# A change to a kernel

A Trainium2 kernel in raw Bass. Each change is traced through the code before it is run; then its result is given, and at the end why.

## The inputs

From the reference program:

~~~python
kernel_name = 'mk_gnn_preln_d4_gnn_r16_18b6f2'
~~~

The reference program's inputs, by name, type and shape:

~~~text
x: float32 [3125, 128]
src: int32 [100000]
dst: int32 [100000]
edge_attr_16: float32 [100000, 16]
edge_type_8: int32 [100000]
edge_weight: float32 [100000]
L0_gnn_W: float32 [128, 128]
L0_gnn_att_src: float32 [8, 16]
L0_gnn_att_dst: float32 [8, 16]
L0_gnn_bias: float32 [128]
L0_gnn_gamma: float32 [128]
L0_gnn_beta: float32 [128]
L1_gnn_comp1: float32 [8, 8]
L1_gnn_V1: float32 [8, 128, 128]
L1_gnn_bias1: float32 [128]
L1_gnn_comp2: float32 [8, 8]
L1_gnn_V2: float32 [8, 128, 128]
L1_gnn_bias2: float32 [128]
L2_gnn_Wq: float32 [128, 512]
L2_gnn_bq: float32 [512]
L2_gnn_Wk: float32 [128, 512]
L2_gnn_bk: float32 [512]
L2_gnn_Wv: float32 [128, 512]
L2_gnn_bv: float32 [512]
L2_gnn_Wskip: float32 [128, 128]
L2_gnn_bskip: float32 [128]
L2_gnn_Wbeta: float32 [384]
L2_gnn_gn_weight: float32 [128]
L2_gnn_gn_bias: float32 [128]
L2_gnn_gn_mean_scale: float32 [128]
L3_gnn_ee_w1: float32 [16, 128]
L3_gnn_ee_b1: float32 [128]
L3_gnn_ee_g1: float32 [128]
L3_gnn_ee_bb1: float32 [128]
L3_gnn_ee_w2: float32 [128, 128]
L3_gnn_ee_b2: float32 [128]
L3_gnn_mlp_w1: float32 [128, 128]
L3_gnn_mlp_b1: float32 [128]
L3_gnn_mlp_g1: float32 [128]
L3_gnn_mlp_bb1: float32 [128]
L3_gnn_mlp_w2: float32 [128, 128]
L3_gnn_mlp_b2: float32 [128]
L3_gnn_mlp_g2: float32 [128]
L3_gnn_mlp_bb2: float32 [128]
~~~

## The kernel

This version passes the check below. Parts that the changes do not touch are left out, as marked.

~~~python
import functools
from contextlib import ExitStack
import concourse.bass as bass
from concourse import mybir
F32 = mybir.dt.float32
I32 = mybir.dt.int32
ALU = mybir.AluOpType
ACT = mybir.ActivationFunctionType
AX_X = mybir.AxisListType.X
P = 128
N = 3125
E = 100000
# ... lines 13 to 19 left out
K = 2 * SS
SETS = K // 8
# ... lines 22 to 37 left out
NW = NT * D
ARENA = 30720
def build(nc, t, out):
    ctx = ExitStack()
    with ctx:
# ... lines 43 to 45 left out
        def sem(name):
            stage_sems.append(nc.alloc_semaphore(name=name))
            return stage_sems[-1]
# ... lines 49 to 64 left out
        drel = sb("drel", [P, K])
# ... lines 66 to 72 left out
        ident = sb("ident", [P, P])
        ones = sb("ones", [P, P])
        lastmask = sb("lastmask", [P, P])
        iota_row = sb("iota_row", [P, P])
# ... lines 77 to 79 left out
        PS = ctx.enter_context(nc.psum_tensor("PS", [P, 4096], F32))
# ... lines 81 to 97 left out
        edge_sum = dram("edge_sum", [P, NW])
# ... lines 99 to 105 left out
        def v3(ap, n=D):
            return ap.rearrange("p (t f) -> p t f", f=n)
        def bc_in(ap, n):
            return ap.unsqueeze(len(ap.shape)).to_broadcast(list(ap.shape) + [n])
        def bc_mid(ap, n):
            return ap.unsqueeze(1).to_broadcast([ap.shape[0], n, ap.shape[1]])
        def bcast_load(eng, dst, src):
            return eng.dma_start(dst, src.partition_broadcast(P))
# ... lines 114 to 123 left out
        class Chain:
            def __init__(self, name, eng):
                self.sem, self.n, self.eng = sem(name), 0, eng
            def __call__(self, ins):
# ... lines 128 to 133 stand in the diff
            return dram_ap[(NT - 1) * P:N, :]
        GROUPS = [(4 * g, min(4 * g + 4, NT)) for g in range(7)]
        def stage_norm(name, table=False, then=None, beside=None):
# ... lines 137 to 140 left out
            sq, es = A[:, N0 + 128:N0 + 128 + NW], A[:, N0 + 128 + NW:N0 + 128 + 2 * NW]
            with nc.Block() as block:
                if table:
                    @block.sync
                    def _(sp):
# ... lines 146 to 148 left out
                        for g, (a, b) in enumerate(GROUPS):
                            sp.wait_ge(s_h, g + 1)
                            sp.dma_start(rows[:, a:b, :], v3(H[:, a * D:b * D])).then_inc(s_o, 16)
# ... lines 152 to 161 left out
                def _(dve):
# ... lines 163 to 165 left out
                    ch(dve.tensor_reduce(mu, v3(X[:]), AX_X, ALU.add))
                    ch(dve.tensor_scalar(mu, mu, 1.0 / D, None, ALU.mult))
                    for a, b in GROUPS:
                        dve.tensor_tensor(v3(H[:, a * D:b * D]), v3(X[:, a * D:b * D]), bc_in(mu[:, a:b], D),
                                          ALU.subtract).then_inc(s_cen, 1)
                    for g, (a, b) in enumerate(GROUPS):
                        dve.wait_ge(s_sq, g + 1)
                        ins = dve.tensor_reduce(var[:, a:b], v3(sq[:, a * D:b * D]), AX_X, ALU.add)
# ... lines 174 to 179 left out
                    for a, b in GROUPS:
                        ins = dve.scalar_tensor_tensor(v3(H[:, a * D:b * D]), v3(H[:, a * D:b * D]), 0.0,
                                                       bc_in(std[:, a:b], D), ALU.max, ALU.mult)
# ... lines 183 to 236 left out
        def stage_begin():
            s_x, s_row, s_zero = sem("s_x"), sem("s_row"), sem("s_zero")
            s_iota, s_const, s_key, s_keyb = sem("s_iota"), sem("s_const"), sem("s_key"), sem("s_keyb")
# ... lines 240 to 268 left out
            with nc.Block() as block:
                @block.sync
                def _(sp):
                    sp.dma_start(last_i, t["dst"][:, SUPER - 1:SUPER].rearrange("s o -> o s"),
                                 allow_slow_non_contiguous=True).then_inc(s_row, 16)
                    sp.wait_ge(s_zero, 1)
                    sp.dma_start(v3(X[:, 0:(NT - 1) * D]), node_view(t["x"], True)).then_inc(s_x, 16)
                    sp.dma_start(X[0:NLAST, (NT - 1) * D:NW], node_view(t["x"], False)).then_inc(s_x, 16)
# ... lines 277 to 300 left out
                def _(pool):
# ... lines 302 to 304 left out
                    nc.gpsimd.iota(j_i, [[JB, 4]], base=0, channel_multiplier=1).then_inc(s_iota, 1)
# ... lines 306 to 319 left out
                    nc.gpsimd.tensor_tensor(v3(dsts), tab[:, :, 0:D], bc_mid(adb, NT), ALU.mult).then_inc(s_ad, 1)
                @block.scalar
                def _(act):
# ... lines 323 to 330 left out
                    for g, (a, b) in enumerate(GROUPS):
                        act.wait_ge(s_mm, g + 1)
                        nc.scalar.copy(tab[:, a:b, 0:D], v3(PS[:, a * D:b * D])).then_inc(s_ev, 1)
# ... lines 334 to 336 left out
                def _(dve):
                    ch = Chain("c_setup", dve)
                    dve.memset(X[:, (NT - 1) * D:NW], 0.0).then_inc(s_zero, 1)
                    dve.memset(ones[:], 1.0).then_inc(s_const, 1)
                    dve.wait_ge(s_iota, 1)
# ... lines 342 to 347 left out
                    dve.wait_ge(s_row, 16)
# ... lines 349 to 370 left out
                    for g, (a, b) in enumerate(GROUPS):
                        dve.wait_ge(s_sq, g + 1)
                        ins = dve.tensor_reduce(lvar[:, a:b], v3(sq[:, a * D:b * D]), AX_X, ALU.add)
# ... lines 374 to 377 left out
                    for a, b in GROUPS:
                        dve.scalar_tensor_tensor(v3(H[:, a * D:b * D]), v3(H[:, a * D:b * D]), 0.0,
                                                 bc_in(std[:, a:b], D), ALU.max, ALU.mult).then_inc(s_h, 1)
# ... lines 381 to 390 left out
                    ch(dve.tensor_tensor(v3(srcs), tab[:, :, 0:D], bc_mid(asb, NT), ALU.mult))
                    dve.tensor_reduce(tab[:, :, D:D + 8], srcs.rearrange("p (t h c) -> p t h c", t=NT, c=16), AX_X,
                                      ALU.add).then_inc(s_st, 1)
                    for i, dst in enumerate((drel, idx_src, wgt)):
                        for g in range(2):
                            dve.wait_ge(s_tp, 2 * i + g + 1)
                            bank = (2 * i + g) * 512
                            o = dst[:].rearrange("p (j g) -> p g j", g=2)[:, g, :]
# ... lines 399 to 403 left out
                def _(pe):
# ... lines 405 to 411 left out
                    for i, src in enumerate((sl[0], sl[1], raw[2])):
                        for g in range(2):
                            pe.wait_ge(s_ev, min(2 * i + g + 1, 7))
                            for b in range(4):
                                o = (2 * i + g) * 512 + b * JB
                                ins = nc.tensor.transpose(PS[:, o:o + JB],
                                                          src[0:JB, b * SUPER + g * P:b * SUPER + (g + 1) * P],
                                                          ident[0:JB, 0:JB])
                            ins.then_inc(s_tp, 1)
            return ad
        QUERY_M = att[:, 5128:5640], att[:, 5640:5644], att[:, 5644:5648], att[0:4, 5648:5649]
        EDGE_W = [A[:, 30104 + D * i:30104 + D * (i + 1)] for i in range(3)]
# ... lines 424 to 429 stand in the diff
            o += RG * 1024
            Y = [A[:, o + 8 * WY * i:o + 8 * WY * (i + 1)].rearrange("p (k f) -> p k f", f=WY) for i in range(2)]
# ... lines 432 to 434 left out
            M, MW = ([att[:, 2048 * j + 1024 * i:2048 * j + 1024 * (i + 1)] for i in range(2)] for j in range(2))
            pos, need = HT[0:1, 0:SS].bitcast(I32), HT[0:1, SS:SS + SETS].bitcast(I32)
            turns = PlainTurns("s2_pl", plain, 1560)
# ... lines 438 to 441 left out
            m_done, w_done, sum_done, add_done, z_done, r_done, s_ones, s_pos, s_ew = (
                sem("s2_" + x) for x in ("m", "w", "s", "a", "z", "r", "one", "pos", "ew"))
            with nc.Block() as block:
                @block.sync
                def _(sp):
# ... lines 447 to 451 left out
                    for s in range(SETS):
# ... lines 453 to 463 left out
                def _(pool):
                    pool.sem_inc(landed, plain.GROUPS)
                    for g in range(plain.GROUPS, GROUPS_N):
                        if g >= RG:
                            pool.wait_ge(sum_done, 4 * (g - RG + 7))
# ... lines 469 to 481 left out
                def _(act):
                    ahead.scalar(act)
                    turns.scalar(act)
                    ahead.scalar_last(act)
                    for s in range(SETS):
                        act.wait_ge(z_done, s + 1)
                        if s >= 2:
                            act.wait_ge(sum_done, 4 * (s - 1))
# ... lines 490 to 494 left out
                        act.wait_ge(m_done, s + 1)
                        for k in range(8):
                            ins = nc.scalar.activation(MW[s % 2][:, k * P:(k + 1) * P], M[s % 2][:, k * P:(k + 1) * P],
# ... lines 498 to 500 left out
                def _(pe):
# ... lines 502 to 514 left out
                    turns.tensor(pe)
                    ahead.tensor_last(pe)
                    features(0)
                    pe.wait_ge(s_pos, 3)
                    pe.wait_ge(turns.s_row, plain.BLOCKS)
                    for s in range(SETS):
                        if s + 1 < SETS:
# ... lines 522 to 524 left out
                        pe.wait_ge(r_done, s + 1)
                        pe.wait_ge(w_done, s + 1)
                        pe.wait_ge(landed, groups)
                        if s == 0:
                            pe.wait_ge(ahead.s_b7e, 4)
                        for u, e in enumerate(at):
                            if s:
                                pe.wait_ge(add_done, 2 * (4 * s + u - 3))
                            b = u * 512
                            for g in range(2):
# ... lines 535 to 537 left out
                            for g in range(2):
                                k = 2 * u + g
                                ins = nc.tensor.matmul(PS[:, b + D:b + W], M[s % 2][:, k * P:(k + 1) * P],
                                                       Y[s % 2][:, k, :], start=(g == 0), stop=(g == 1))
                            ins.then_inc(sum_done, 1)
                @block.vector
                def _(dve):
                    ch = Chain("s2_c", dve)
                    turns.masks(dve)
# ... lines 547 to 550 left out
                    needed_groups(dve, need, s_pos)
                    dve.tensor_scalar(pos, estep[:], 4 * RG - 1, None, ALU.bitwise_and).then_inc(s_pos, 1)
                    ch(dve.memset(ACC, 0.0))
                    ahead.vector(dve)
                    turns.vector(dve)
# ... lines 556 to 566 stand in the diff
                            onehots(s + 1)
                        if s == 24:
                            dve.wait_ge(s_ew, 48)
                            dve.tensor_tensor(v3(X[:]), v3(X[:]), bc_mid(EDGE_W[2], NT), ALU.add)
                        tiles = load_tiles(mybir.EngineType.DVE, ntile, s * 4, NT - 1)
                        for u, n in enumerate(tiles):
                            ss = 4 * s + u
                            dve.wait_ge(sum_done, ss + 1)
                            for v, (lo, hi) in enumerate(((0, W // 2), (W // 2, W))):
                                if ss or v:
                                    dve.wait_ge(add_done, 2 * ss + v)
                                a = ACC[:, bass.ds(n * W + lo, hi - lo)]
                                dve.tensor_tensor(a, a, PS[:, u * 512 + lo:u * 512 + hi], ALU.add).then_inc(add_done, 1)
            return ACC
        def stage_gat(ad, aside):
# ... lines 582 to 588 stand in the diff
            DB = [A[:, o + 1024 * i:o + 1024 * (i + 1)] for i in range(2)]
            MT = [A[:, o + 2048 + 1024 * i:o + 3072 + 1024 * i] for i in range(2)]
            M = [A[:, o + 4096 + 1024 * i:o + 5120 + 1024 * i] for i in range(2)]
# ... lines 592 to 613 left out
            NS, QUADS = 4, SETS // 8
# ... lines 615 to 617 left out
            BANK = PS[:, 2048:2560]
            quad_src = src_rows.rearrange("(m u v) e -> m u v e", u=4, v=8)
            s_src = [sem(f"f_src{q}") for q in range(2)]
            dist_done, sel_act, sel_dve, pick_done, rows_done, turned, freed, made, s_ws, s_keep = (
                sem("f_" + x) for x in ("dist", "sela", "seld", "pick", "rows", "turned", "freed", "made", "ws", "keep"))
            kf, kl, cont = (HT[0:2, K * i:K * (i + 1)] for i in range(3))
            link, back = A[0:2, 28800:28800 + K], A[0:2, 29632:29632 + K]
            full = [sem(f"f_g{q}") for q in range(RG)]
            s_db = [sem(f"f_db{q}") for q in range(2)]
            s_kd = [sem(f"f_kd{q}") for q in range(2)]
            (mt_done, s_ab, mm_done, read_done, e_done, t1_done, x_done, mask_done, f_done, t2_done, r_done, d_ready,
             fx_done, pq_ready, t3_done, p_done, d_done, t4_done, ex_done, scale_done, m_done, y_done, sum_done,
             add_done, copy_done, s_row, w_done) = (sem("f_" + x) for x in (
# ... lines 631 to 641 left out
            def act_chunks(s):
                return [NA * (q - 1) + ACT_TILES.index(c) for q, c in chunks(s) if c in ACT_TILES] if s < SETS else []
            def flag(c):
                return kf[:, 32 * c:32 * c + 1]
            def step_of(s):
                return (s // 4 - 1, s % 4) if 4 <= s < SETS + 4 else (None, None)
            with nc.Block() as block:
                @block.sync
                def _(sp):
# ... lines 651 to 663 left out
                    sp.dma_start(kf, slots[:, 0:1].rearrange("c o -> o c").to_broadcast([2, K]),
                                 allow_slow_non_contiguous=True).then_inc(s_row, 16)
                    sp.dma_start(kl, slots[:, P - 1:P].rearrange("c o -> o c").to_broadcast([2, K]),
                                 allow_slow_non_contiguous=True).then_inc(s_row, 16)
                    sp.dma_start(r0, drel_rows.rearrange("(c j) e -> c (j e)", j=16)[:, 0:1].rearrange("c o -> o c")
                                 .to_broadcast([2, CH]), allow_slow_non_contiguous=True).then_inc(s_row, 16)
                    load_key(0)
                    load_key(1)
                    sp.dma_start(tab_h.rearrange("(t p) f -> p t f", p=P), v3(H[:])).then_inc(s_keep, 16)
# ... lines 673 to 676 left out
                    for s in range(2, SETS):
# ... lines 678 to 690 left out
                    sp.dma_start(v3(X[:, 0:(NT - 1) * D]), node_view(t["x"], True)).then_inc(s_keep, 16)
                    sp.dma_start(X[0:NLAST, (NT - 1) * D:NW], node_view(t["x"], False)).then_inc(s_keep, 16)
                    sp.dma_start(v3(H[:]), tab_h.rearrange("(t p) f -> p t f", p=P)).then_inc(s_keep, 16)
# ... lines 694 to 706 left out
                def _(act):
                    def onehots(s):
                        act.wait_ge(s_db[s % 2], 16 * (s // 2 + 1))
                        if s >= 2:
                            act.wait_ge(mm_done, s - 1)
                        nc.scalar.activation(MT[s % 2], DB[s % 2], ACT.Abs, bias=pidx[:, 0:1], scale=-1.0
                                             ).then_inc(s_ab, 1)
                        act.wait_ge(s_ab, s + 1)
                        nc.scalar.activation(MT[s % 2], MT[s % 2], ACT.Relu, bias=ones[:, 0:1], scale=-1.0
                                             ).then_inc(mt_done, 1)
                    def copy_weights(s):
                        act.wait_ge(ex_done, s // 4 + 1)
                        if s >= 2:
                            act.wait_ge(sum_done, 4 * (s - 1))
# ... lines 721 to 737 left out
                    def rows_out(q):
                        act.wait_ge(pick_done, NT * q)
                        nc.scalar.copy(ROWS_T, BANK).then_inc(rows_done, 1)
                    def rows_back(q):
                        act.wait_ge(turned, q)
                        nc.scalar.copy(ROWS_T, BANK).then_inc(freed, 1)
# ... lines 744 to 750 left out
                    onehots(0)
                    for s in range(SETS + LAG):
                        if s + 1 < SETS:
                            onehots(s + 1)
                        if s >= LAG:
                            copy_weights(s - LAG)
                        if s % 8 == 7 and s < SETS - 8:
                            rows_out(s // 8 + 1)
                        c, b = step_of(s)
                        if b == 0:
# ... lines 761 to 763 left out
                            nc.scalar.copy(XS, B7[:, 128:384]).then_inc(x_done, 1)
                        elif b == 2:
                            act.wait_ge(d_ready, c + 1)
                            nc.scalar.activation(fx, dd, ACT.Exp, scale=flag(c)).then_inc(fx_done, 1)
                        elif b == 3:
                            act.wait_ge(t4_done, c + 1)
                            if c >= 2:
                                act.wait_ge(y_done, 4 * (c - 1))
                            nc.scalar.activation(EXP[c % 2], B7[:, 128:384], ACT.Exp).then_inc(w_done, 1)
                            if c >= 2:
                                act.wait_ge(copy_done, 4 * (c - 1))
                            nc.scalar.activation(EX[c % 2], B7[:, 128:384], ACT.Exp).then_inc(ex_done, 1)
# ... lines 776 to 782 left out
                        if s % 8 == 7 and s < SETS - 8:
                            rows_back(s // 8 + 1)
                        if s + 2 < SETS and picked(s + 2):
                            row_in(s + 2)
                @block.vector
# ... lines 788 to 793 stand in the diff
                        ch(dve.memset(cont[:, 0:1], -BIG))
                        ch(dve.tensor_tensor(cont[:, 1:K], kf[:, 1:K], kl[:, 0:K - 1], ALU.not_equal))
# ... lines 796 to 809 left out
                        ch(dve.tensor_copy(delta, ident[0:2, 0:2]))
                    def masks(c):
# ... lines 812 to 814 left out
                        ch(dve.tensor_tensor(r, bc_mid(k[:, 1:P], 2), bc_mid(k[:, 0:P - 1], 2), ALU.not_equal))
# ... lines 816 to 824 left out
                    def chain(c):
# ... lines 826 to 829 left out
                        dve.tensor_copy(l3[:, :, 1:33], bc_mid(link[:, sl], 4))
                        dve.tensor_copy(b3, bc_mid(back[:, sl], 4))
                        dve.tensor_scalar(OH, iota_row[0:2, :], r0[:, c:c + 1], None, ALU.is_equal)
                        dve.wait_ge(t2_done, c + 1)
                        dve.tensor_copy(t3[:, :, 1:33], B7[0:2, 256:384].rearrange("p (h j) -> p h j", j=32))
                        ch(dve.tensor_copy(F32_, B7[0:2, 128:256]))
# ... lines 836 to 838 left out
                        ch(dve.tensor_tensor(p3, r3[:, :, 0:32], bc_mid(cont[:, sl], 4), ALU.add))
                        dve.tensor_tensor(q3[:, :, 0:31], rb3[:, :, 1:32], bc_mid(cont[:, 32 * c + 1:32 * c + 32], 4),
# ... lines 841 to 844 left out
                        dve.scalar_tensor_tensor(BD.rearrange("p (g h) -> p g h", g=2), bc_mid(fx, 2), -1.0,
                                                 bc_in(delta, 4), ALU.add, ALU.mult).then_inc(pq_ready, 1)
                    def maxima(c):
                        dve.wait_ge(t3_done, c + 1)
                        dve.tensor_copy(f8, B7[:, 136:144])
                        ch(dve.tensor_copy(pq, B7[:, 128:132]))
# ... lines 851 to 859 left out
                    def rescale(c):
# ... lines 861 to 863 left out
                        ch(dve.scalar_tensor_tensor(a, bc_in(f8, 17), 1.0, a, ALU.add, ALU.mult))
                    def add_up(s):
# ... lines 866 to 868 left out
                        for u, n in enumerate(tiles):
                            ss = 4 * s + u
                            dve.wait_ge(sum_done, ss + 1)
                            dve.wait_ge(add_done, ss + 1)
                            a, b = ACC[:, bass.ds(n * W, W)], (ss % RS) * 512
                            dve.tensor_tensor(a, a, PS[:, b:b + W], ALU.add).then_inc(add_done, 1)
# ... lines 875 to 884 stand in the diff
                        w = EXP[c % 2].rearrange("p (h j) -> p j h", j=32)[:, 8 * q:8 * q + 8, :]
                        g = G[:, (s % RG) * 1088:(s % RG + 1) * 1088].rearrange("p (k f) -> p k f", f=136)
                        dve.tensor_tensor(Y[s % 2][:, :, :, 0:16],
                                          g[:, :, 0:D].rearrange("p k (h c) -> p k h c", h=8), bc_in(w, 16), ALU.mult
                                          ).then_inc(y_done, 1)
                    def select(q, c):
# ... lines 891 to 895 left out
                        dve.tensor_scalar(SEL[i % NS], SRC[q % 2], node[:, c:c + 1], None, ALU.is_equal
                                          ).then_inc(sel_dve, 1)
                    def scores(s):
# ... lines 899 to 915 left out
                        dve.tensor_tensor(e3, B7[:, 0:64].rearrange("p (k h) -> p k h", h=8), g[:, :, D:D + 8], ALU.add
# ... lines 917 to 921 left out
                    for s in range(SETS + LAG + 1):
# ... lines 923 to 927 left out
                        if LAG <= s < SETS + LAG:
# ... lines 929 to 931 left out
                        if s < SETS:
# ... lines 933 to 939 left out
                def _(pe):
# ... lines 941 to 952 left out
                    def softmax_step(s):
# ... lines 954 to 964 left out
                        elif b == 1:
# ... lines 966 to 968 left out
                            nc.tensor.transpose(B7[0:2, 256:384], s3[:, :, P - 1], ident[:]).then_inc(t2_done, 1)
                        elif b == 2:
# ... lines 971 to 973 left out
                            nc.tensor.matmul(B7[:, 136:144], OH, BD, start=True, stop=True).then_inc(t3_done, 1)
                        else:
                            pe.wait_ge(d_done, c + 1)
                            for g in range(2):
                                ins = nc.tensor.transpose(B7[:, 128 + 128 * g:256 + 128 * g],
                                                          DX[:, 128 * g:128 * (g + 1)], ident[:])
                            ins.then_inc(t4_done, 1)
                    def sums(s, half):
                        for u in range(2 * half, 2 * half + 2):
# ... lines 983 to 986 left out
                            for g in range(2):
                                k = 2 * u + g
                                ins = nc.tensor.matmul(PS[:, b:b + W], M[s % 2][:, k * P:(k + 1) * P],
                                                       Y[s % 2][:, k, :, :].rearrange("p h c -> p (h c)"),
                                                       start=(g == 0), stop=(g == 1))
                            ins.then_inc(sum_done, 1)
                    def pick(q, c):
# ... lines 994 to 1000 left out
                        nc.tensor.matmul(BANK, X[:, c * D:(c + 1) * D], SEL[i % NS], start=(c == 0), stop=(c == NT - 1)
                                         ).then_inc(pick_done, 1)
                    def turn(q):
                        pe.wait_ge(rows_done, q)
                        for u in range(4):
                            ins = nc.tensor.transpose(BANK[:, u * P:(u + 1) * P], ROWS_T[:, u * P:(u + 1) * P], ident[:])
                        ins.then_inc(turned, 1)
                    for s in range(SETS + LAG):
                        if s < SETS:
                            score_products(s)
                        if s >= SETS and step_of(s)[1] is not None:
# ... lines 1012 to 1016 left out
                        if s < SETS and step_of(s)[1] is not None:
# ... lines 1018 to 1020 left out
                        if s < SETS:
# ... lines 1022 to 1026 left out
        def stage_sum(name, table, bias, aside, plan, plain):
            RG, RM, GROUPS_N = plain.RG, 4, -(-ST // 4)
            G = A[:, 0:RG * 1024]
            M = [att[:, 1024 * i:1024 * (i + 1)] for i in range(RM)]
            pos = HT[0:1, 2368:2368 + SS].bitcast(I32)
            first = A[:, 30208:30720]
            turns = PlainTurns(name + "_pl", plain, 0)
            full = plain.full
            stage_sems.extend(full)
            s_first, s_pos, m_done, sum_done = (sem(name + x) for x in ("_first", "_pos", "_m", "_s"))
            with nc.Block() as block:
                @block.sync
                def _(sp):
                    sp.dma_start(v3(first), bias.unsqueeze(0).unsqueeze(0).to_broadcast([P, 4, D])).then_inc(s_first, 16)
                    aside.loads(sp)
                    aside.stores(sp)
                @block.scalar
                def _(act):
                    turns.scalar(act)
# ... lines 1046 to 1048 left out
                def _(pool):
                    for g in range(plain.GROUPS, GROUPS_N):
                        if g >= RG:
                            pool.wait_ge(sum_done, g - RG + 7)
# ... lines 1053 to 1059 left out
                def _(dve):
                    parts = aside.vector(dve)
                    parts.update(plan.vector(dve))
                    dve.tensor_scalar(pos, estep[:], 4 * RG - 1, None, ALU.bitwise_and).then_inc(s_pos, 1)
                    turns.masks(dve)
                    for s in range(SETS):
                        if s in parts:
                            parts[s]()
                        if s == RM:
                            turns.vector(dve)
                        m = M[s % RM]
                        if s >= RM:
                            dve.wait_ge(sum_done, s - RM + 1)
                        for k in range(8):
                            c = s * 8 + k
                            ins = dve.tensor_scalar(m[:, k * P:(k + 1) * P], iota_row[:], drel[:, c:c + 1],
                                                    wgt[:, c:c + 1], ALU.is_equal, ALU.mult)
                        ins.then_inc(m_done, 1)
                @block.tensor
                def _(pe):
                    parts = aside.tensor(pe)
                    turns.tensor(pe)
                    pe.wait_ge(s_first, 16)
                    for b in range(7):
                        nc.tensor.matmul(PS[:, b * 512:(b + 1) * 512], ident[:], first, start=True, stop=True)
                    pe.wait_ge(s_pos, 1)
                    for s in range(SETS):
# ... lines 1087 to 1090 left out
                        pe.wait_ge(m_done, s + 1)
                        if s < plain.GROUPS:
                            pe.wait_ge(turns.s_row, 8 * (s + 1))
                        elif s < GROUPS_N:
                            pe.wait_ge(full[s % RG], 128 * (s // RG) + 16 * min(8, 2 * ST - 8 * s))
                        for u, (n, e) in enumerate(zip(tiles, at)):
                            acc = PS[:, bass.ds(n * D, D)]
                            for g in range(2):
                                k = 2 * u + g
                                ins = nc.tensor.matmul(acc, M[s % RM][:, k * P:(k + 1) * P],
                                                       G[:, bass.ds(e * (2 * D) + g * D, D)],
                                                       start=False, stop=True, skip_group_check=True)
                        ins.then_inc(sum_done, 1)
        def stage_last_sum(name, table):
            RG, RM, NS, GROUPS_N, QUADS = 16, 4, 8, -(-ST // 4), ST // 16
# ... lines 1106 to 1109 left out
            SRC = [A[:, o + 512 * i:o + 512 * (i + 1)].bitcast(I32) for i in range(2)]
            o += 1024
# ... lines 1112 to 1124 stand in the diff
            def gathers(g):
                return 7 if g < 4 * QUADS else min(8, 2 * ST - 8 * g)
# ... lines 1127 to 1129 left out
            with nc.Block() as block:
# ... lines 1131 to 1140 left out
                def _(pool):
                    for g in range(GROUPS_N):
                        if g >= RG:
                            pool.wait_ge(sum_done, g - RG + 7)
# ... lines 1145 to 1151 left out
                def _(act):
# ... lines 1153 to 1167 left out
                    def rows_out(q):
                        act.wait_ge(pick_done, NT * (q + 1))
                        nc.scalar.copy(ROWS_T, BANK).then_inc(rows_done, 1)
                    def rows_in(q):
                        act.wait_ge(turn_done, q + 1)
                        if 4 * q >= RG:
                            act.wait_ge(sum_done, 4 * q + 3 - RG + 7)
                        o = (4 * q % RG) * 1024
                        nc.scalar.copy(G[:, o:o + 4096].rearrange("p (g k) -> p g k", g=4)[:, :, 7 * D:8 * D], v3(BANK)
# ... lines 1177 to 1185 left out
                        if j >= NA + 4 and (j - 4) % NA == 0:
                            rows_in((j - 4) // NA - 1)
# ... lines 1188 to 1193 stand in the diff
                        if c == DVE_TILES[0]:
                            dve.wait_ge(s_src[q % 2], 16 * (q // 2 + 1))
                        if i >= NS:
                            dve.wait_ge(pick_done, i - NS + 1)
                        dve.tensor_scalar(SEL[i % NS], SRC[q % 2], node[:, c:c + 1], None, ALU.is_equal
# ... lines 1199 to 1201 left out
                    for s in range(SETS):
                        for q, c in chunks(s):
                            if c in DVE_TILES:
                                select(q, c)
# ... lines 1206 to 1215 stand in the diff
                        i = NT * q + c
                        if c in DVE_TILES:
# ... lines 1218 to 1222 left out
                        nc.tensor.matmul(BANK, H[:, c * D:(c + 1) * D], SEL[i % NS], start=(c == 0),
                                         stop=(c == NT - 1)).then_inc(pick_done, 1)
                    def turn(q):
                        pe.wait_ge(rows_done, q + 1)
                        for u in range(4):
# ... lines 1228 to 1235 stand in the diff
                    pe.wait_ge(s_pos, 1)
                    for s in range(SETS):
# ... lines 1238 to 1243 left out
                        pe.wait_ge(m_done, s + 1)
# ... lines 1245 to 1248 left out
                        for u, (n, e) in enumerate(zip(tiles, at)):
                            acc = PS[:, bass.ds(n * D, D)]
                            for g in range(2):
                                k = 2 * u + g
                                ins = nc.tensor.matmul(acc, M[s % RM][:, k * P:(k + 1) * P],
                                                       G[:, bass.ds(e * (2 * D) + g * D, D)],
                                                       start=False, stop=True, skip_group_check=True)
                        ins.then_inc(sum_done, 1)
        def bn_vector(dve, ch, Z, gamma, beta, v, mean_scale=None, by_group=None):
# ... lines 1258 to 1263 left out
            for a, b in GROUPS:
                dve.tensor_tensor(v3(Z[:, a * D:b * D]), v3(Z[:, a * D:b * D]), bc_mid(mean, b - a), ALU.subtract
# ... lines 1266 to 1272 left out
            ch(dve.tensor_tensor(v3(Z), v3(Z), bc_mid(std, NT), ALU.mult))
            if by_group is None:
                ch(dve.tensor_tensor(v3(Z), v3(Z), bc_mid(beta, NT), ALU.add))
                return
            for a, b in GROUPS:
                z = v3(Z[:, a * D:b * D])
                dve.tensor_tensor(z, z, bc_mid(beta, b - a), ALU.add).then_inc(by_group, 1)
# ... lines 1280 to 1292 left out
        def stage_gat_end(ACC):
# ... lines 1294 to 1300 left out
            with nc.Block() as block:
# ... lines 1302 to 1307 left out
                def _(dve):
# ... lines 1309 to 1316 left out
                    for a, b in GROUPS:
                        z = v3(Z[:, a * D:b * D])
                        dve.tensor_tensor(z, z, bc_mid(bias, b - a), ALU.add).then_inc(bn[0], 1)
# ... lines 1320 to 1329 left out
        class PlainRows:
# ... lines 1331 to 1338 left out
            def loads(self, sp):
                if self.load:
                    sp.dma_start(self.idx, t["src_t"][:, 0:self.BLOCKS]).then_inc(self.s_ix, 16)
            def store(self, sp, s_h):
                sp.wait_ge(s_h, 7)
                sp.dma_start(tab_x.rearrange("(t p) f -> p t f", p=P), v3(H[:])).then_inc(self.s_tab, 16)
# ... lines 1345 to 1353 left out
        class PlainTurns:
# ... lines 1355 to 1365 left out
            def tensor(self, pe):
                n = self.plain.BLOCKS
                def turn(b):
# ... lines 1369 to 1372 left out
                    nc.tensor.transpose(PS[:, o:o + P], self.row(b), ident[:]).then_inc(self.s_turn, 1)
# ... lines 1374 to 1387 left out
            def scalar(self, act):
# ... lines 1389 to 1397 left out
                for b in range(n):
                    if b + 1 < n:
                        turned(b + 1)
                    if b % 2:
                        act.wait_ge(self.s_z, b + 1)
                        if b >= 3:
                            act.wait_ge(self.s_row, b - 1)
# ... lines 1405 to 1408 left out
            def masks(self, dve):
                m3 = self.mask.rearrange("p (b r) -> p b r", r=R_REL)
                dve.tensor_tensor(m3, bc_in(self.plain.typ, R_REL), bc_mid(iota_row[:, 0:R_REL], self.plain.BLOCKS),
                                  ALU.is_equal).then_inc(self.s_mask, 1)
            def vector(self, dve):
                dve.wait_ge(self.s_mask, 1)
                for b in range(self.plain.BLOCKS):
# ... lines 1416 to 1418 left out
                    else:
                        dve.wait_ge(self.s_z, b + 1)
                        m = bc_in(self.mask[:, R_REL * b:R_REL * (b + 1)], D)
                        dve.tensor_tensor(v3(w), v3(PS[:, 0:1024]), m, ALU.mult).then_inc(self.s_t, 1)
# ... lines 1423 to 1427 left out
                    dve.tensor_tensor(self.row(b), w[:, 0:D], w[:, D:2 * D], ALU.add).then_inc(self.s_row, 1)
# ... lines 1429 to 1528 left out
        class EdgeSum:
            def __init__(self, name, ACC):
                self.s_t, self.s_te, self.s_mm, self.s_out, self.s_x, self.s_b, self.s_s = (
                    sem(name + x) for x in ("_t", "_te", "_mm", "_out", "_x", "_b", "_s"))
# ... lines 1533 to 1537 left out
            def vector(self, dve):
                dve.tensor_copy(self.degree, self.a3[:, :, 2 * D]).then_inc(self.s_b, 1)
                dve.tensor_tensor(v3(X[:]), self.a3[:, :, 0:D], v3(X[:]), ALU.add).then_inc(self.s_x, 1)
# ... lines 1541 to 1643 left out
        class Queries:
# ... lines 1645 to 1658 left out
            def sync(self, sp, s_h):
                sp.dma_start(npair, pair_n.rearrange("c p -> (c p)").unsqueeze(0)).then_inc(self.s_np, 16)
                sp.wait_ge(s_h, 7)
                sp.dma_start(tab_x.rearrange("(t p) f -> p t f", p=P), v3(H[:])).then_inc(self.s_tab, 16)
# ... lines 1663 to 1733 left out
        def stage_attention(pairs):
# ... lines 1735 to 1764 left out
            (s_nf, s_ct, s_hot, s_cp, s_cpe, s_one, s_nb, turn_done, xt_done, score_done, mask_done, t_done, d_done,
             p_done, f_done, back_done, pb_done, sum_done, acc_done) = (sem("a_" + x) for x in (
# ... lines 1767 to 1769 left out
            with nc.Block() as block:
# ... lines 1771 to 1789 left out
                def _(pool):
                    for g in range(pairs.AHEAD, NG):
                        if g >= RG:
                            pool.wait_ge(sum_done, 2 * (g - RG + 1))
                        pairs.gather(pool, g)
                @block.tensor
                def _(pe):
# ... lines 1797 to 1828 left out
                    def sums(g):
# ... lines 1830 to 1833 left out
                        for v in range(2):
# ... lines 1835 to 1840 left out
                            ins.then_inc(sum_done, 1)
# ... lines 1842 to 1851 left out
                def _(act):
# ... lines 1853 to 1862 left out
                    def move_back(g):
                        act.wait_ge(back_done, g + 1)
                        if g >= 2:
                            act.wait_ge(sum_done, 2 * (g - 1))
# ... lines 1867 to 1891 left out
                def _(dve):
# ... lines 1893 to 1904 left out
                    dve.tensor_scalar(hot, nf[0:TN, :], pidx[0:TN, 0:1], None, ALU.is_equal).then_inc(s_hot, 1)
# ... lines 1906 to 1937 left out
                    def add_up(g, u, n):
                        if u == 0:
                            dve.wait_ge(f_done, g + 1)
                        if u % 2 == 0:
                            dve.wait_ge(sum_done, 2 * g + u // 2 + 1)
# ... lines 1943 to 1958 left out
        def stage_transformer_end(ACC):
# ... lines 1960 to 1979 left out
            with nc.Block() as block:
# ... lines 1981 to 1997 left out
                def _(pe):
                    pe.wait_ge(s_ra, 1)
                    nc.tensor.transpose(PS[0:TN4, 1024:1024 + P], ra, ident[:]).then_inc(s_at, 1)
# ... lines 2001 to 2050 left out
                def _(dve):
# ... lines 2052 to 2057 left out
                    def normalise(g):
                        lo, hi = GROUPS[g]
                        z = a4[:, 4 * lo:4 * hi, 0:D]
                        dve.tensor_tensor(z, z, bc_in(rd[:, 4 * lo:4 * hi], D), ALU.mult).then_inc(s_zn, 1)
# ... lines 2062 to 2151 left out
        class PairRows:
# ... lines 2153 to 2164 left out
            def vector(self, dve):
# ... lines 2166 to 2168 left out
                dve.tensor_tensor(d3, i3, bc_in(pair_base[0:PB, :], P), ALU.subtract).then_inc(self.s_d, 1)
# ... lines 2170 to 2214 left out
        class EdgeStatistics:
# ... lines 2216 to 2239 left out
            def stores(self, sp):
                sp.wait_ge(self.s_row, 1)
# ... lines 2242 to 2274 left out
            def vector(self, dve):
# ... lines 2276 to 2293 left out
                def centre():
# ... lines 2295 to 2299 left out
                    dve.tensor_tensor(a3, a3, bc_mid(mean[0:EP, :], EQ), ALU.subtract).then_inc(self.s_cen, 1)
                def fold():
# ... lines 2302 to 2318 left out
                    dve.tensor_tensor(row, row, self.bb1[0:1, :], ALU.add).then_inc(self.s_row, 1)
                return {18: masks, 20: column_parts, 23: centre, 37: fold}
        def stage_mlp(Z):
# ... lines 2322 to 2334 left out
            with nc.Block() as block:
                @block.sync
                def _(sp):
# ... lines 2338 to 2343 left out
                    for i in range(3):
                        sp.wait_ge(s_out, 2 * i + 2)
                        sp.dma_start(rows[:, 8 * i:8 * i + 8, :], v3(Z[:, 8 * i * D:8 * (i + 1) * D])).then_inc(s_st, 16)
                    sp.wait_ge(s_out, 7)
                    sp.dma_start(node_view(out, False), Z[0:NLAST, (NT - 1) * D:NW]).then_inc(s_st, 16)
# ... lines 2349 to 2414 left out
        plain = PlainRows("p1", A[:, 29184:30208], 4, 0, True)
# ... lines 2416 to 2419 left out
        plain = PlainRows("p2", PLAIN_W, 3, PLAIN_AT, False)
# ... lines 2421 to 2471 left out
~~~

## The check

Each version is built for the chip and then run in the instruction-level simulator with its race detector on. The run must end, and the outputs must be finite and agree with the reference within bounds. A version can fail by a data race, a semaphore race, a deadlock, NaN or inf, wrong values, a read of memory that it has not written, or a refusal by the build. The simulator fills memory that was never written with NaN and refuses most reads of bytes that still belong to an earlier tile.

## Change 1, to the kernel above

~~~diff
--- before.py
+++ after.py
@@ -128,6 +128,8 @@
                 self.n += 1
                 ins.then_inc(self.sem, 1)
                 self.eng.wait_ge(self.sem, self.n)
+        def onehot_set(dve, dst, iota_ps, s):
+            return dve.tensor_tensor(v3(dst), bc_mid(iota_ps, 8), bc_in(drel[:, 8 * s:8 * s + 8], P), ALU.is_equal)
         def node_view(dram_ap, full):
             if full:
                 return dram_ap[0:(NT - 1) * P, :].rearrange("(t p) f -> p t f", p=P)
@@ -424,6 +426,7 @@
         PLAIN_AT, PLAIN_W = 6432, A[:, 29000:30024]
         def stage_edges(table, edge_w, ahead, plain):
             RG, GROUPS_N, W, WY = plain.RG, -(-ST // 4), 2 * D + 1, D + 1
+            IOTA = PS[:, 3 * 512 + 384:4 * 512]
             ACC = A[:, 0:NT * W]
             o = PLAIN_AT
             G = A[:, o:o + RG * 1024]
@@ -556,11 +559,8 @@
                     def onehots(s):
                         if s >= 2:
                             dve.wait_ge(sum_done, 4 * (s - 1))
-                        for k in range(8):
-                            c = 8 * s + k
-                            ins = dve.tensor_scalar(M[s % 2][:, k * P:(k + 1) * P], iota_row[:], drel[:, c:c + 1], None,
-                                                    ALU.is_equal)
-                        ins.then_inc(m_done, 1)
+                        onehot_set(dve, M[s % 2], IOTA, s).then_inc(m_done, 1)
+                    ch(dve.tensor_copy(IOTA, iota_row[:]))
                     onehots(0)
                     for s in range(SETS):
                         if s + 1 < SETS:
@@ -582,7 +582,7 @@
             LAG, RG = 8, 12
             CH = SETS // 4
             RS, W = 4, 136
-            B7 = PS[:, 3584:4096]
+            B7, IOTA = PS[:, 3584:4096], PS[:, 3968:4096]
             EXP = [PS[:, 2560 + 512 * i:2816 + 512 * i] for i in range(2)]
             G = A[:, 256:256 + RG * 1088]
             o = 256 + RG * 1088
@@ -788,6 +788,7 @@
                 def _(dve):
                     ch = Chain("f_c", dve)
                     relation = aside.vector(dve)
+                    ch(dve.tensor_copy(IOTA, iota_row[:]))
                     dve.memset(ACC, 0.0).then_inc(add_done, 1)
                     def flags():
                         dve.wait_ge(s_row, 48)
@@ -875,10 +876,7 @@
                     def weigh(s):
                         if s >= 2:
                             dve.wait_ge(sum_done, 4 * (s - 1))
-                        for k in range(8):
-                            ins = dve.tensor_scalar(M[s % 2][:, k * P:(k + 1) * P], iota_row[:],
-                                                    drel[:, 8 * s + k:8 * s + k + 1], None, ALU.is_equal)
-                        ins.then_inc(m_done, 1)
+                        onehot_set(dve, M[s % 2], IOTA, s).then_inc(m_done, 1)
                         c, q = s // 4, s % 4
                         dve.wait_ge(w_done, c + 1)
                         dve.wait_ge(full[s % RG], landed_count(s))
@@ -1112,13 +1110,13 @@
             ROWS_T = A[:, o:o + 512]
             zeros = A[:, 30208:30720]
             assert o + 512 <= 30208
-            BANK = PS[:, 3584:4096]
+            BANK, IOTA = PS[:, 3584:4096], PS[:, 3456:3584]
             M = [att[:, 1024 * i:1024 * (i + 1)] for i in range(RM)]
             pos = HT[0:1, 2368:2368 + SS].bitcast(I32)
             last_src = t["src"][0:16 * QUADS].rearrange("(q u v) e -> q u v e", u=4, v=4)
             full = [sem(f"{name}_g{q}") for q in range(RG)]
             s_src = [sem(f"{name}_src{q}") for q in range(2)]
-            s_pos = sem(name + "_pos")
+            s_pos, s_iota = sem(name + "_pos"), sem(name + "_iota")
             m_done, sum_done, s_zero = sem(name + "_m"), sem(name + "_s"), sem(name + "_z")
             sel_act, sel_dve, pick_done, rows_done, turn_done, made, dist_done = (
                 sem(name + x) for x in ("_sela", "_seld", "_pick", "_rows", "_turn", "_made", "_dist"))
@@ -1188,6 +1186,8 @@
                 @block.vector
                 def _(dve):
                     dve.memset(zeros, 0.0).then_inc(s_zero, 1)
+                    dve.tensor_copy(IOTA, iota_row[:]).then_inc(s_iota, 1)
+                    dve.wait_ge(s_iota, 1)
                     dve.tensor_scalar(pos, estep[:], 4 * RG - 1, None, ALU.bitwise_and).then_inc(s_pos, 1)
                     def select(q, c):
                         i = NT * q + c
@@ -1206,10 +1206,7 @@
                         m = M[s % RM]
                         if s >= RM:
                             dve.wait_ge(sum_done, s - RM + 1)
-                        for k in range(8):
-                            ins = dve.tensor_scalar(m[:, k * P:(k + 1) * P], iota_row[:],
-                                                    drel[:, s * 8 + k:s * 8 + k + 1], None, ALU.is_equal)
-                        ins.then_inc(m_done, 1)
+                        onehot_set(dve, m, IOTA, s).then_inc(m_done, 1)
                 @block.tensor
                 def _(pe):
                     def pick(q, c):
@@ -1228,8 +1225,9 @@
                             ins = nc.tensor.transpose(BANK[:, u * P:(u + 1) * P], ROWS_T[:, u * P:(u + 1) * P], ident[:])
                         ins.then_inc(turn_done, 1)
                     pe.wait_ge(s_zero, 1)
-                    for b in range(7):
+                    for b in range(6):
                         nc.tensor.matmul(PS[:, b * 512:(b + 1) * 512], ident[:], zeros, start=True, stop=True)
+                    nc.tensor.matmul(PS[:, 3072:NW], ident[:], zeros[:, 0:NW - 3072], start=True, stop=True)
                     for c in range(NT):
                         pick(0, c)
                     turn(0)
~~~

### Trace

1. The hunks in order.
- Helper `onehot_set`: one `tensor_tensor` with inputs IOTA (PSUM) and `drel` (SBUF), output [P, 1024].
- `stage_edges`: IOTA = PS[:, 1920:2048], bank 3, copied through `ch` just before `onehots(0)`. The eight `tensor_scalar` become one op, with one increment of `m_done`.
- `stage_gat`: IOTA = PS[:, 3968:4096], that is B7[:, 384:512] in bank 7. It is copied after `aside.vector(dve)`, and `weigh` uses it.
- `stage_last_sum`: IOTA = PS[:, 3456:3584], bank 6, with a new semaphore `s_iota`. The zeroing of bank 6 shrinks from 512 columns to 3072:NW.

2. Operand legality. D is 128, because `G` has 1024 columns per group and `rows_in` takes 7*D:8*D of them. `v3(dst)` turns [P, 1024] into [P, 8, 128]. `bc_mid(iota_ps, 8)` gives [P, 8, 128] with a zero middle step. `bc_in(drel[:, 8*s:8*s+8], P)` gives [P, 8, 128] with a zero last step. The shapes agree. The Trainium skill's PSUM page lets a VectorE instruction take at most one tensor from PSUM: IOTA is that one, and `drel` is in SBUF. Both start at partition 0, so the quadrant hazard is absent. IOTA is written as fp32, which meets the 4-byte write rule. All three slices start on 4-byte boundaries.

3. Values. The old op for k compared `iota_row` with `drel[:, 8s+k]` and wrote columns k*P:(k+1)*P. The new op writes element (k, j) = (iota[j] == drel[8s+k]), which is the same. At s = 0 it reads columns 0..7, and at s = 1 it reads 8..15. The last set, SETS-1, ends at K, the width of `drel`. The `tensor_scalar` form with `None` as second scalar applied only `is_equal`, so no weight is lost. In `stage_sum`, where `wgt` is multiplied in, the old loop stays.

4. Do the waits still count correctly? Before, only the last of eight instructions carried `then_inc(m_done, 1)`. Now the single one does, so `wait_ge(m_done, s + 1)`, PE's in the last sum and ACT's in edges, keeps its meaning and covers the whole set. The WAR waits stay in front: `sum_done >= 4*(s-1)` for two buffers in edges and gat (s = 2 needs 4, the four sums of set 0), and `s - RM + 1` in the last sum (s = 4 needs 1). No count drifts.

5. IOTA read after write on the same engine. The VectorE page says its DRAIN does not make this safe, so a semaphore is needed. Edges and gat use `ch(...)`, which increments and then waits for its own count. The last sum has `.then_inc(s_iota, 1)` followed by `dve.wait_ge(s_iota, 1)`. Nothing else increments `s_iota`, and its name is new. The RAW question is closed in all three stages.

6. `stage_last_sum`, bank 6 columns. NW = 25*128 = 3200. The six matmuls cover 0:3072, and the added one covers 3072:3200 with `zeros[:, 0:128]`, matching the output width. Does an accumulator tile reach beyond? The printed destination is `bass.ds(n * D, D)`. For the last node tile, n = 24, it is 3072:3200. IOTA begins at 3456, so there is a gap of 256 columns. The zeros matmul has `start=True` and sets the bits of its 128 columns, so the later `start=False` sums add onto zero. The start clears bits over the whole bank, but only bits, and IOTA is read as data. The picks and turns in BANK are in bank 7 and clear nothing in bank 6.

7. Had the old `for b in range(7)` stayed, it would have overwritten 3456:3584 with zeros, unordered with the DVE copy. The narrowed matmul removes this, so no byte of IOTA is written by PE here.

8. Can the shared bank itself be a fault? PE may write tile 24 at 3072:3200 for set s while DVE builds set s+1 from 3456:3584. `m_done` and `sum_done` with RM = 4 do not keep them apart. The PSUM page says that two engines in one bank and quadrant collide on the chip even at disjoint columns. In edges, the u = 3 sums write 1536:1793 while DVE may read 1920:2048 for `onehots(s + 1)`. In gat, PE writes B7 columns while `weigh` reads 384:512. On silicon all three are exposed.

9. Does the check count disjoint columns of a bank as a conflict? The unchanged gat code is evidence. ACT reads `B7[:, 128:384]` after `t4_done`, while DVE reads `B7[:, 0:64]` and PE writes other columns of B7 for later steps. ACT's `onehots(s + 1)` is issued before that B7 read, so `mt_done` does not hold PE back until the read ends. Part of the waits of `score_products` is left out, so this is strong but not complete evidence that the check goes by bytes. The exposure remains as a residual risk.

10. Bytes of bank 3 in `stage_edges`. W = 257, so at u = 3 the two products write b:b+D and b+D:b+W, ending at 1793. IOTA starts at 1920. The DVE adds read up to 1793. The `start=(g == 0)` matmuls clear only bits.

11. `PlainTurns` in that stage: DVE reads `PS[:, 0:1024]` for one parity, and the other half may lie in 1024:2048. The IOTA copy stands after `turns.vector(dve)`, which ends each block with an add into `self.row(b)` using the masked product. All z reads are therefore behind it, as far as the lines print.

12. `ahead.tensor_last(pe)` follows `turns.tensor(pe)` on PE, and nothing printed orders its PSUM writes with DVE's IOTA copy. PE waits for `ahead.s_b7e` at s == 0 just before the sums. The body is left out, as is that of `features`. If either used 1920:2048, IOTA would be raced; the name `s_b7e` hints at bank 7. It stays open and cannot be claimed as a fault.

13. Bytes of B7 in gat. Printed accesses are 0:64, 128:132, 136:144, 128:256, 256:384 and 128:384. The transposes with g = 1 end at 384, and B7[0:2, 256:384] ends there too. IOTA's 384:512 touches none of them. BANK is 2048:2560. EXP is 2560:2816 and 3072:3328. Sums use banks 0 to 3 and width 136. The body of `aside` is left out.

14. Deadlock. The copies wait on nothing from another engine. In gat, the copy precedes the `add_done` memset and only delays it. In the last sum, `s_zero` is incremented before the IOTA copy, so PE starts as before.

15. Weighing. Shapes, values, counts, RAW waits and printed columns all hold. The riskiest new access is the IOTA read in bank 6 beside the dynamic sums; for bytes it closes with `nc.tensor.matmul(PS[:, 3072:NW], ...)` and tile 24 ending at 3200. What remains is a check by bank, or an unseen PSUM user in `ahead` or `aside`; either would appear as a race. The forecast is a pass.

Verdict before the run: it passes the check (chance of passing: 70 in 100).

### Result

The version failed with a data race.

~~~text
PsumBankConflict: PSUM bank conflict (core 0): PE WRITE(PS) and the earlier DVE WRITE(PS) both use PSUM bank 7, partitions 0-31, and nothing orders them: the earlier instruction is DVE instruction #65 and engine PE is only synchronized with DVE instructions through #64.
Prior Instruction I-5556 : DVE TensorCopy out=[dt.float32@PS_set+3968:[[4096, 128], [1, 128]]] in=[dt.float32@iota_row_set:[[128, 128], [1, 128]]]  update:S[f_c]++1
Current Instruction I-14633 :  PE Matmult out=[dt.float32@PS_set+3584:[[4096, 128], [1, 8]]] in=[dt.float32@arena_set:R[PE_tmp_14631][[30720, 128], [1, 8]], dt.float32@arena_set+15360:[[30720, 128], [1, 128]]] start_tensor_calc=True stop_tensor_calc=True tile_size=(128, 128) tile_position=(0, 0) 
~~~

## Why change 1 failed

Another version passed the same check. Against the failing version (the hunks that bear on the fault; 2 others are left out):

~~~diff
--- before.py
+++ after.py
@@ -530,6 +530,8 @@
                         pe.wait_ge(landed, groups)
                         if s == 0:
                             pe.wait_ge(ahead.s_b7e, 4)
+                        if s == 0:
+                            pe.wait_ge(m_done, 2)
                         for u, e in enumerate(at):
                             if s:
                                 pe.wait_ge(add_done, 2 * (4 * s + u - 3))
@@ -557,14 +559,12 @@
                     ahead.vector(dve)
                     turns.vector(dve)
                     def onehots(s):
-                        if s >= 2:
-                            dve.wait_ge(sum_done, 4 * (s - 1))
                         onehot_set(dve, M[s % 2], IOTA, s).then_inc(m_done, 1)
+                    dve.wait_ge(turns.s_row, plain.BLOCKS)
                     ch(dve.tensor_copy(IOTA, iota_row[:]))
                     onehots(0)
+                    onehots(1)
                     for s in range(SETS):
-                        if s + 1 < SETS:
-                            onehots(s + 1)
                         if s == 24:
                             dve.wait_ge(s_ew, 48)
                             dve.tensor_tensor(v3(X[:]), v3(X[:]), bc_mid(EDGE_W[2], NT), ALU.add)
@@ -572,6 +572,8 @@
                         for u, n in enumerate(tiles):
                             ss = 4 * s + u
                             dve.wait_ge(sum_done, ss + 1)
+                            if u == 3 and s + 2 < SETS:
+                                onehots(s + 2)
                             for v, (lo, hi) in enumerate(((0, W // 2), (W // 2, W))):
                                 if ss or v:
                                     dve.wait_ge(add_done, 2 * ss + v)
@@ -582,8 +584,9 @@
             LAG, RG = 8, 12
             CH = SETS // 4
             RS, W = 4, 136
-            B7, IOTA = PS[:, 3584:4096], PS[:, 3968:4096]
+            B7 = PS[:, 3584:4096]
             EXP = [PS[:, 2560 + 512 * i:2816 + 512 * i] for i in range(2)]
+            IOTA = [PS[:, 2816 + 512 * i:2944 + 512 * i] for i in range(2)]
             G = A[:, 256:256 + RG * 1088]
             o = 256 + RG * 1088
             DB = [A[:, o + 1024 * i:o + 1024 * (i + 1)] for i in range(2)]
@@ -622,6 +625,7 @@
                 sem("f_" + x) for x in ("dist", "sela", "seld", "pick", "rows", "turned", "freed", "made", "ws", "keep"))
             kf, kl, cont = (HT[0:2, K * i:K * (i + 1)] for i in range(3))
             link, back = A[0:2, 28800:28800 + K], A[0:2, 29632:29632 + K]
+            s_iota = sem("f_iota")
             full = [sem(f"f_g{q}") for q in range(RG)]
             s_db = [sem(f"f_db{q}") for q in range(2)]
             s_kd = [sem(f"f_kd{q}") for q in range(2)]
@@ -767,6 +771,8 @@
                             nc.scalar.activation(fx, dd, ACT.Exp, scale=flag(c)).then_inc(fx_done, 1)
                         elif b == 3:
                             act.wait_ge(t4_done, c + 1)
+                            if c == 0:
+                                act.wait_ge(s_iota, 1)
                             if c >= 2:
                                 act.wait_ge(y_done, 4 * (c - 1))
                             nc.scalar.activation(EXP[c % 2], B7[:, 128:384], ACT.Exp).then_inc(w_done, 1)
@@ -788,7 +794,10 @@
                 def _(dve):
                     ch = Chain("f_c", dve)
                     relation = aside.vector(dve)
-                    ch(dve.tensor_copy(IOTA, iota_row[:]))
+                    for a in IOTA:
+                        ins = dve.tensor_copy(a, iota_row[:])
+                    ins.then_inc(s_iota, 1)
+                    dve.wait_ge(s_iota, 1)
                     dve.memset(ACC, 0.0).then_inc(add_done, 1)
                     def flags():
                         dve.wait_ge(s_row, 48)
@@ -876,9 +885,9 @@
                     def weigh(s):
                         if s >= 2:
                             dve.wait_ge(sum_done, 4 * (s - 1))
-                        onehot_set(dve, M[s % 2], IOTA, s).then_inc(m_done, 1)
                         c, q = s // 4, s % 4
                         dve.wait_ge(w_done, c + 1)
+                        onehot_set(dve, M[s % 2], IOTA[c % 2], s).then_inc(m_done, 1)
                         dve.wait_ge(full[s % RG], landed_count(s))
                         w = EXP[c % 2].rearrange("p (h j) -> p j h", j=32)[:, 8 * q:8 * q + 8, :]
                         g = G[:, (s % RG) * 1088:(s % RG + 1) * 1088].rearrange("p (k f) -> p k f", f=136)
@@ -1110,13 +1123,13 @@
             ROWS_T = A[:, o:o + 512]
             zeros = A[:, 30208:30720]
             assert o + 512 <= 30208
-            BANK, IOTA = PS[:, 3584:4096], PS[:, 3456:3584]
+            BANK = PS[:, 3584:4096]
             M = [att[:, 1024 * i:1024 * (i + 1)] for i in range(RM)]
             pos = HT[0:1, 2368:2368 + SS].bitcast(I32)
             last_src = t["src"][0:16 * QUADS].rearrange("(q u v) e -> q u v e", u=4, v=4)
             full = [sem(f"{name}_g{q}") for q in range(RG)]
             s_src = [sem(f"{name}_src{q}") for q in range(2)]
-            s_pos, s_iota = sem(name + "_pos"), sem(name + "_iota")
+            s_pos = sem(name + "_pos")
             m_done, sum_done, s_zero = sem(name + "_m"), sem(name + "_s"), sem(name + "_z")
             sel_act, sel_dve, pick_done, rows_done, turn_done, made, dist_done = (
                 sem(name + x) for x in ("_sela", "_seld", "_pick", "_rows", "_turn", "_made", "_dist"))
@@ -1186,8 +1199,6 @@
                 @block.vector
                 def _(dve):
                     dve.memset(zeros, 0.0).then_inc(s_zero, 1)
-                    dve.tensor_copy(IOTA, iota_row[:]).then_inc(s_iota, 1)
-                    dve.wait_ge(s_iota, 1)
                     dve.tensor_scalar(pos, estep[:], 4 * RG - 1, None, ALU.bitwise_and).then_inc(s_pos, 1)
                     def select(q, c):
                         i = NT * q + c
@@ -1206,7 +1217,10 @@
                         m = M[s % RM]
                         if s >= RM:
                             dve.wait_ge(sum_done, s - RM + 1)
-                        onehot_set(dve, m, IOTA, s).then_inc(m_done, 1)
+                        for k in range(8):
+                            ins = dve.tensor_scalar(m[:, k * P:(k + 1) * P], iota_row[:],
+                                                    drel[:, s * 8 + k:s * 8 + k + 1], None, ALU.is_equal)
+                        ins.then_inc(m_done, 1)
                 @block.tensor
                 def _(pe):
                     def pick(q, c):
@@ -1225,9 +1239,8 @@
                             ins = nc.tensor.transpose(BANK[:, u * P:(u + 1) * P], ROWS_T[:, u * P:(u + 1) * P], ident[:])
                         ins.then_inc(turn_done, 1)
                     pe.wait_ge(s_zero, 1)
-                    for b in range(6):
+                    for b in range(7):
                         nc.tensor.matmul(PS[:, b * 512:(b + 1) * 512], ident[:], zeros, start=True, stop=True)
-                    nc.tensor.matmul(PS[:, 3072:NW], ident[:], zeros[:, 0:NW - 3072], start=True, stop=True)
                     for c in range(NT):
                         pick(0, c)
                     turn(0)
~~~

In `stage_gat` the change puts IOTA at `PS[:, 3968:4096]`, the tail of `B7 = PS[:, 3584:4096]`. Both lie in bank 7 (3584 = 7*512). DVE writes it with `ch(dve.tensor_copy(IOTA, iota_row[:]))`. That increments only `f_c`, on which only DVE waits. The message shows PE synchronized through DVE #64, and the copy is #65. PE's matmul into 3584, 8 columns (likely a score product), is therefore unordered with it. The bytes are disjoint, but the deciding rule, in the message and in the PSUM page, is bank and partitions.

The passing kernel had no IOTA copy in PSUM, and `weigh` read `iota_row` from SBUF.

The repair moves IOTA to 2816 and 3328, beside EXP in banks 5 and 6. ACT waits for `s_iota` before its first EXP write. `weigh` waits for `w_done` before `onehot_set`, and from the third chunk on, ACT's `y_done` wait holds its next write behind those reads. This orders the accesses, so it is a cure.

A chip is exposed too. The page measured PSUM_COLLISION for TensorE writes against VectorE reads or writes in one bank and quadrant, disjoint columns included. The early copy itself may miss the matmul in time. The recurring IOTA reads in `weigh` beside PE's B7 writes are the likelier overlap (not run).

The trace in hindsight. Step 9 went wrong. Step 8 had cited the bank rule and named the gat exposure, but step 9 inferred that "the check goes by bytes" from B7 accesses whose waits it had not all seen. Step 13 then closed gat by columns: "IOTA's 384:512 touches none of them". Step 14 looked only for deadlock and never asked which semaphore tells PE that the copy ended. `Chain` shows that `f_c` does not: only DVE waits for it.

Steps 6, 10 and 15 closed the other stages by bytes as well. In the last sum PE waits only for `s_zero`, incremented before the copy, and then writes 3072:NW in the same bank 6. In edges `onehots(s + 1)` reads bank 3 beside the u = 3 sums. No run shows either pair. The passing version has neither: the last sum returns to `iota_row`, and edges builds set s + 2 after `sum_done` for u = 3 and before the adds on which PE's next write to bank 3 waits, with `pe.wait_ge(m_done, 2)` for the start.

To carry over. When a constant is moved into a spare part of a PSUM bank, every write and read of it must be ordered against every other engine's access to that bank and quadrant; disjoint columns do not help, and a semaphore that only the writing engine awaits orders nothing for the others by itself, without a later increment that they await.
